# A change to a kernel

A Trainium2 kernel in raw Bass. Each change is traced through the code before it is run; then its result is given, and at the end why.

## The inputs

From the reference program:

~~~python
kernel_name = 'mk_adaln_d1_jaxref_r4_2e6611'
~~~

The reference program's inputs, by name, type and shape:

~~~text
L0_attn_x: float32 [16, 512, 256]
L0_attn_qkv_w: float32 [768, 256]
L0_attn_qkv_b: float32 [768]
L0_attn_proj_w: float32 [256, 256]
L0_attn_proj_b: float32 [256]
L0_ffn_gate_kernel: float32 [256, 16]
L0_ffn_gate_bias: float32 [16]
L0_ffn_w_gate: float32 [16, 256, 128]
L0_ffn_w_up: float32 [16, 256, 128]
L0_ffn_w_down: float32 [16, 128, 256]
L0_ffn_sw_gate: float32 [256, 256]
L0_ffn_sw_up: float32 [256, 256]
L0_ffn_sw_down: float32 [256, 256]
L0_c: float32 [16, 256]
L0_wmod: float32 [256, 1536]
~~~

## The kernel

This version passes the check below. Parts that the changes do not touch are left out, as marked.

~~~python
from contextlib import ExitStack
import numpy as np
import concourse.bass as bass
from concourse import mybir
F32 = mybir.dt.float32
F32R = mybir.dt.float32r
BF16 = mybir.dt.bfloat16
ALU = mybir.AluOpType
ACT = mybir.ActivationFunctionType
AX = mybir.AxisListType
P = 128
NB, N, C = 16, 512, 256
H, HD = 16, 16
HALF = HD // 2
E, M = 16, 128
SLOTS = E + 2
TT = N // P
CT = C // P
Q4 = H // 4
LN_EPS = 1e-5
TOPK_EPS = 1e-20
ROUTE_SCALE = 2.5
GATE_MIN = 0.25
SM_SCALE = float(HD) ** -0.5
CONST_DMAS = 11
SENTINEL = -3.0e38
Q_PART = (0, 0, 1, 1, 0, 2)
K_PART = (0, 1, 0, 1, 2, 0)
GROUPS = len(Q_PART)
ROWS = GROUPS * HD
SHIFT_ROWS = 2
SA, CA, GA, GPB, SB, CB, GB = range(0, 14, 2)
MODS = 14
PAIRS = H * TT // 2
RING = PAIRS + 2
TILES = H * TT
GRP = TILES // 4
LN_STEPS = 3 * TT + 1
ROPE_STEPS = 12
PART_STEPS = 8
NORM_STEPS = 4
RT_STEPS = 32
STACK_DMAS = 2 * 2 * GROUPS
SHARED = SLOTS - E
MAX_SLOTS = range(1, 8)
EXP_GROUPS = {8: 4, 9: 3, 10: 3, 11: 3, 12: 3}
FOLDED = 2
FOLD_SLOTS = MAX_SLOTS[:-1]
ROWS_SLOT = MAX_SLOTS[-1] + 1
FOLD_STEPS = 5
LOAD_X = 3
LN1_STATS, LN1_ROWS, LN1_TURN, LN1_SPLIT = 9, 10, 11, 12
TAIL = 13
VW = HD + 1
def build(nc, x, cT, wmod, wqkv, qkb, vb, pw, pb, gk, gb, wffn, cosT, sinT, ident_in, tri_in, out):
    ctx = ExitStack()
    with ctx:
        def sb(name, shape, dt=F32):
            return ctx.enter_context(nc.sbuf_tensor(name, shape, dt))
        def sem(name):
            return ctx.enter_context(nc.semaphore(name))
# ... lines 62 to 70 left out
        ident = sb("ident", [P, P])
# ... lines 72 to 91 left out
        hf = sb("hf", [P, CT, N])
# ... lines 93 to 106 left out
        cd = nc.dram_tensor("combine_rows", [E, N], F32, kind="Internal").ap()
        S4 = ctx.enter_context(nc.psum_tensor("S4", [P, 4, N], F32))
        S = [S4[:, i, :] for i in range(4)]
        G = ctx.enter_context(nc.psum_tensor("G", [P, N], F32))
        U = ctx.enter_context(nc.psum_tensor("U", [P, N], F32))
        Y = [ctx.enter_context(nc.psum_tensor(f"Y{i}", [P, N], F32)) for i in range(2)]
        O = S[3]
# ... lines 114 to 136 left out
        rs_ = cut(5, 4 * TT)
# ... lines 138 to 148 left out
        def upper(ap):
            return ap.bitcast(BF16)[:, 1::2]
# ... lines 151 to 162 left out
        s_ht1, s_ht2 = sem("s_ht1"), sem("s_ht2")
        s_he1, s_he2 = sem("s_he1"), sem("s_he2")
# ... lines 165 to 175 left out
        s_rd = sem("s_rd")
# ... lines 177 to 185 left out
        s_at = sem("s_at")
        s_rs = sem("s_rs")
        s_lg = sem("s_lg")
        s_la = sem("s_la")
        s_rt = sem("s_rt")
        s_ct = sem("s_ct")
        s_ce = sem("s_ce")
# ... lines 193 to 202 left out
        s_yt = sem("s_yt")
        s_ya = sem("s_ya")
        s_out = sem("s_out")
        s_x2 = sem("s_x2")
        def later(b):
            return not isinstance(b, int) or b > 0
# ... lines 209 to 231 left out
        ring_act, ring_dve = by_act.count(True), by_act.count(False)
        steps_of_folds = FOLD_STEPS * len(FOLD_SLOTS)
        def maxima_of(e):
            own = [item for item in ring_of[e] if item not in folded.get(e, [])]
            return own[0:2] + [("fold", e - 1)] * (e - 1 in folded) + own[2:]
# ... lines 237 to 251 left out
        def _(sp):
# ... lines 253 to 260 left out
            def shift_rows(b, half):
                sp.wait_ge(s_rd, ring_dve * b + nth[ring_at[("rows", half)]])
                for part in range(SHIFT_ROWS):
                    dst = qs[ROWS + part:ROWS + part + 1, half * 8:half * 8 + 8, :] \
                        .rearrange("o h n -> o (h n)").rearrange("o (r q) -> o r q", q=P)
                    sp.dma_start(dst, mT[:, half, part, :]).then_inc(s_mrow[half], 16)
# ... lines 267 to 289 left out
            def store(f):
                sp.wait_ge(s_ya, 2 * f + 4)
                sp.nop(nofuse=True)
                sp.dma_start(out_t[f], x2[:, :, :]).then_inc(s_out, 16)
# ... lines 294 to 313 left out
            def iteration(b, first=False, last=False):
                f = b - 1
                for e in range(0 if first else 1, SLOTS):
                    if e == rows_slot[0] + 1:
                        shift_rows(b, 0)
                    if e == rows_slot[1] + 1:
                        shift_rows(b, 1)
                    if first:
                        if e >= 2:
                            sp.wait_ge(s_wlo, 2 * (e - 1))
                        sp.dma_start(stage[e % 2][:, 0:768], wffn[e]).then_inc(s_stage[e % 2], 16)
                    elif 3 <= e + 1 < E:
                        load_cb(f, e + 1)
                    if e == LOAD_X and not last:
                        load_x_ln(b, first)
                    if e == LN1_TURN:
                        load_x_res(b, last)
                    if e == TAIL and not last:
                        stack(b + 1, 0)
                    if e == TAIL + 2 and not last:
                        stack(b + 1, 1)
                combine_rows(b)
                if not first:
                    store(f)
                keep_residual(b, first)
# ... lines 339 to 341 left out
            for dst, src in ((c_raw.rearrange("p (c b) -> p c b", c=CT), cT.rearrange("(c p) b -> p c b", p=P)),
# ... lines 343 to 347 left out
                             (qkb_s[:, :], qkb), (pb_s[:, :], pb), (pw_s[:, :, :], pw)):
                sp.dma_start(dst, src).then_inc(s_const, 16)
            stack(0, 0)
            stack(0, 1)
# ... lines 352 to 372 left out
            def in_low(f, e):
                pool.wait_ge(s_ih, SLOTS * f + e + 1)
                if e or later(f):
                    pool.wait_ge(s_dn, SLOTS * f + e)
                pool.tensor_tensor(in_lo[:, :], ff[:, e % 2, :], in_hi[:, :].bitcast(F32),
                                   ALU.subtract).then_inc(s_fp, 1)
            def remainders(n, t, which):
                for r in range(2):
                    k = PART_STEPS * n + 4 * t + 2 * which + r
                    pool.wait_ge(s_pa, k + 1)
                    dst = rope_a[r] if which == 0 else parts[t][:, 2, r, :]
                    pool.tensor_tensor(dst, rope_a[r], parts[t][:, which, r, :], ALU.subtract).then_inc(s_pp, 1)
            def rstd(n, s_ln, ve, r, s_r):
                pool.wait_ge(s_ln, LN_STEPS * n + 2 * TT + 1)
                pool.tensor_tensor(r[:, :], ve[:, :], mhalf[:, :], ALU.pow).then_inc(s_r, 1)
            def h_low(b):
                for c in range(CT):
                    pool.wait_ge(s_hh2, 2 * b + c + 1)
                    pool.tensor_tensor(h_lo[:, c, :], hf[:, c, :], h_hi[:, c, :].bitcast(F32),
                                       ALU.subtract).then_inc(s_hs2, 1)
# ... lines 393 to 401 left out
            def iteration(b, first=False, last=False):
                f = b - 1
                for e in range(0 if first else 1, SLOTS):
                    if first:
                        weights_lo(e)
                    if e == SLOTS - 1:
                        h_low(b)
                    if not first:
                        combine(f, e)
                    if not last:
                        if e == LN1_ROWS:
                            rstd(b + 1, s_ln1, ve1, rstd1, s_rstd1)
                        if e == TAIL:
                            remainders(b + 1, 0, 0)
                        if e == TAIL + 2:
                            remainders(b + 1, 1, 1)
                    if not first:
                        in_low(f, e)
                    if not last:
                        if e == TAIL:
                            remainders(b + 1, 0, 1)
                        if e == TAIL + 1:
                            remainders(b + 1, 1, 0)
                    if e == TAIL + 1:
                        rstd(b, s_ln2, ve2, rstd2, s_rstd2)
                combine(b, 0)
                in_low(b, 0)
# ... lines 429 to 441 left out
        def _(act):
            def mod(b, k):
                return modB[:, bass.ds(b * MODS + k, 1)]
            def gate_tanh(f, e):
                act.wait_ge(s_g, SLOTS * f + e + 1)
                if e >= 2 or later(f):
                    act.wait_ge(s_fp, 2 * SLOTS * f + 2 * e - 2)
                act.activation(ff[:, e % 2, :], G[:, :], ACT.Tanh, scale=0.5).then_inc(s_th, 1)
            def in_high(f, e):
                act.wait_ge(s_fd, 2 * SLOTS * f + 2 * e + 2)
                if e or later(f):
                    act.wait_ge(s_dn, SLOTS * f + e)
                act.activation(in_hi[:, :], ff[:, e % 2, :], ACT.Copy).then_inc(s_ih, 1)
            def copy_pair(b, e, j):
                slot = FOLD_SLOTS.index(e)
                i = ring_at[folded[e][j]]
                act.wait_ge(s_smx, RING * b + i + 1)
                if slot >= 2:
                    act.wait_ge(s_fo, steps_of_folds * b + FOLD_STEPS * (slot - 2) + 1)
                lo = 0 if i % 2 == 0 else 2
                act.activation(tiles_b[slot % 2][:, 2 * j:2 * j + 2, :], S4[:, lo:lo + 2, :],
                               ACT.Copy).then_inc(s_ra, 1)
            def exp_group(b, g):
                for j in range(4):
                    s = 4 * g + j
                    act.wait_ge(s_st, TILES * b + s + 1)
                    if j == 0 and g >= 2:
                        act.wait_ge(s_pv, GRP * b + g - 1)
                    act.activation(pt[:, g % 2, j, :], S[s % 3], ACT.Exp, scale=SM_SCALE).then_inc(s_ex, 1)
            def h_evac(n, banks, s_ht, s_he, scale, bias):
                for c in range(CT):
                    act.wait_ge(s_ht, 2 * n + 2)
                    act.activation(hf[:, c, :], banks[c], ACT.Identity, scale=mod(n, scale + c),
                                   bias=mod(n, bias + c)).then_inc(s_he, 1)
            def part_copies(n, t, which):
                for r in range(2):
                    if which == 0:
                        act.wait_ge(s_rope, ROPE_STEPS * n + 6 * t + 3 * (r + 1))
                    else:
                        act.wait_ge(s_pp, PART_STEPS * n + 4 * t + r + 1)
                    act.activation(parts[t][:, which, r, :], rope_a[r], ACT.Copy).then_inc(s_pa, 1)
            def proj_evac(b):
                for c in range(CT):
                    act.wait_ge(s_pj, 2 * b + c + 1)
                    act.activation(hf[:, c, :], S[2 + c], ACT.Identity, scale=mod(b, GA + c),
                                   bias=mod(b, GPB + c)).then_inc(s_ae, 1)
            def logits_copy(b):
                act.wait_ge(s_lg, 2 * b + 1)
                act.copy(nrm[0:E, :], S[2][0:E, :]).then_inc(s_la, 1)
            def router_tanh(b):
                act.wait_ge(s_lg, 2 * b + 2)
                if later(b):
                    act.wait_ge(s_rt, RT_STEPS * b)
                act.activation(rv[:, :, :].rearrange("p t e -> p (t e)"), S[3][:, 0:TT * E], ACT.Tanh,
                               scale=0.5).then_inc(s_la, 1)
            def combine_copy(f):
                act.wait_ge(s_ct, f + 1)
                act.copy(nrm[0:E, :], S[0][0:E, :]).then_inc(s_ce, 1)
            def y_evac(f):
                act.wait_ge(s_dn, SLOTS * (f + 1))
                for c in range(CT):
                    act.activation(hf[:, c, :], Y[c][:, :], ACT.Copy, scale=mod(f, GB + c)).then_inc(s_ye, 1)
            def h_high(b, first):
                act.wait_ge(s_he2, 2 * b + 2)
                if not first:
                    act.wait_ge(s_u, SLOTS * b)
                for c in range(CT):
                    act.activation(h_hi[:, c, :], hf[:, c, :], ACT.Copy).then_inc(s_hh2, 1)
            def weights_hi(e):
                act.wait_ge(s_stage[e % 2], 16 * (e // 2 + 1))
                st = stage[e % 2]
                act.activation(wgu_hi[:, e, :, :, :].rearrange("p a c m -> p (a c m)"), st[:, 0:512],
                               ACT.Copy).then_inc(s_whi, 1)
                act.activation(wd_hi[:, e, :], st[:, 512:768], ACT.Copy).then_inc(s_whi, 1)
            def iteration(b, first=False, last=False):
                f = b - 1
                for e in range(0 if first else 1, SLOTS):
                    if e == LN1_TURN and not last:
                        h_evac(b + 1, (G[:, :], U[:, :]), s_ht1, s_he1, CA, SA)
                    gs = groups_of.get(e, [])
                    if e == LN1_TURN:
                        for g in gs[0:1]:
                            exp_group(b, g)
                    if first:
                        weights_hi(e)
                    else:
                        gate_tanh(f, e)
                    for j in range(len(folded.get(e, []))):
                        copy_pair(b, e, j)
                    for g in gs[1:3] if e == LN1_TURN else gs[0:3]:
                        exp_group(b, g)
                    if e == TAIL and not last:
                        part_copies(b + 1, 0, 0)
                    if e == TAIL + 2 and not last:
                        part_copies(b + 1, 1, 1)
                    if e == TAIL + 3:
                        logits_copy(b)
                    if e == SLOTS - 1:
                        h_high(b, first)
                        combine_copy(b)
                        gate_tanh(b, 0)
                    if not first:
                        in_high(f, e)
                    for g in gs[3:]:
                        exp_group(b, g)
                    if e == TAIL:
                        if not last:
                            part_copies(b + 1, 0, 1)
                        proj_evac(b)
                    if e == TAIL + 1 and not last:
                        part_copies(b + 1, 1, 0)
                    if e == TAIL + 2:
                        h_evac(b, S[2:4], s_ht2, s_he2, CB, SB)
                    if e == TAIL + 3:
                        router_tanh(b)
                if not first:
                    y_evac(f)
                in_high(b, 0)
            act.wait_ge(s_const, 16 * CONST_DMAS)
            act.activation(c_tanh, c_raw, ACT.Tanh, scale=0.5).then_inc(s_cact, 1)
            act.wait_ge(s_pre, PRE_STEPS)
# ... lines 563 to 575 left out
        def _(pe):
            def split_mm(out_ap, w_hi, w_lo, x_hi, x_lo, first, last):
                pe.matmul(out_ap, w_hi, x_hi, start=first, stop=False)
                pe.matmul(out_ap, w_hi, x_lo, start=False, stop=False)
                return pe.matmul(out_ap, w_lo, upper(x_hi), start=False, stop=last)
            def gate(f, e, turned=False):
                if e == 0:
                    pe.wait_ge(s_hs2, 2 * f + 2)
                if e or later(f):
                    pe.wait_ge(s_fd, 2 * SLOTS * f + 2 * e - 1)
                if e == LN1_TURN and turned:
                    pe.wait_ge(s_he1, 2 * f + 6)
                for c in range(CT):
                    mm = split_mm(G[:, :], wgu_hi[:, e, 0, c, :], wgu_lo[:, e, 0, c, :],
                                  h_hi[:, c, :], h_lo[:, c, :], c == 0, c == CT - 1)
                mm.then_inc(s_g, 1)
            def up(f, e):
                if e or later(f):
                    pe.wait_ge(s_fd, 2 * SLOTS * f + 2 * e)
                for c in range(CT):
                    mm = split_mm(U[:, :], wgu_hi[:, e, 1, c, :], wgu_lo[:, e, 1, c, :],
                                  h_hi[:, c, :], h_lo[:, c, :], c == 0, c == CT - 1)
                mm.then_inc(s_u, 1)
            def down(f, e, halves=range(CT)):
                for c in halves:
                    if c == 0:
                        pe.wait_ge(s_ih, SLOTS * f + e + 1)
                        pe.wait_ge(s_fp, 2 * SLOTS * f + 2 * e + 2)
                    mm = split_mm(Y[c][:, :], wd_hi[:, e, c * P:(c + 1) * P], wd_lo[:, e, c * P:(c + 1) * P],
                                  in_hi[:, :], in_lo[:, :], e == 0, e == SLOTS - 1)
                    if c == CT - 1:
                        mm.then_inc(s_dn, 1)
            def max_item(b, item):
                kind, k = item
                i = ring_at[item]
                banks = (S[0], S[1]) if i % 2 == 0 else (S[2], S[3])
                if i >= 2:
                    if by_act[i - 2]:
                        pe.wait_ge(s_ra, ring_act * b + nth[i - 2])
                    else:
                        pe.wait_ge(s_rd, ring_dve * b + nth[i - 2])
                elif i == 0:
                    pe.wait_ge(s_stk, 16 * STACK_DMAS * (b + 1))
                    pe.wait_ge(s_vb, TT * (b + 1))
                    if later(b):
                        pe.wait_ge(s_ce, b)
                elif later(b):
                    pe.wait_ge(s_ya, 2 * b)
                if kind == "pair":
                    for j in range(2):
                        h, q = divmod(2 * k + j, TT)
                        mm = pe.matmul(banks[j], qs[0:ROWS, h, q * P:(q + 1) * P], ks[0:ROWS, h, :],
                                       start=True, stop=True)
                    mm.then_inc(s_smx, 1)
                else:
                    pe.wait_ge(s_mm, 4 * b + 2 * k + 2)
                    for part in range(2):
                        mm = pe.transpose(banks[1].bitcast(BF16)[0:32, part * P:(part + 1) * P],
                                          m12[:, k, part, :], ident_b[:, :])
                    mm.then_inc(s_smx, 1)
            def scores_times_v(b, g):
                quad, kt = divmod(g, TT)
                if g == 0:
                    pe.wait_ge(s_mrow[0], 32 * b + 32)
                    pe.wait_ge(s_rd, ring_dve * (b + 1) - 1)
                if quad == 2 and kt == 0:
                    pe.wait_ge(s_mrow[1], 32 * b + 32)
                for j in range(4):
                    s, h = 4 * g + j, 4 * quad + j
                    if s >= 3:
                        pe.wait_ge(s_ex, TILES * b + s - 2)
                    pe.matmul(S[s % 3], ks[0:ROWS + SHIFT_ROWS, h, kt * P:(kt + 1) * P],
                              qs[0:ROWS + SHIFT_ROWS, h, :], start=True, stop=True).then_inc(s_st, 1)
                    if g and j % 2:
                        times_v(b, g - 1, range(j - 1, j + 1))
            def times_v(b, g, heads=range(4)):
                quad, kt = divmod(g, TT)
                if g == 0 and 0 in heads:
                    pe.wait_ge(s_rd, ring_dve * (b + 1))
                if kt == 0 and quad and 0 in heads:
                    pe.wait_ge(s_nm, NORM_STEPS * Q4 * b + NORM_STEPS * (quad - 1) + 1)
# ... lines 657 to 661 left out
                if 3 in heads:
                    mm.then_inc(s_pv, 1)
            def h_transposes(src, banks, s_ht):
                for c in range(CT):
                    for t in range(TT):
                        mm = pe.transpose(banks[c][:, t * P:(t + 1) * P], src[:, t, c * P:(c + 1) * P], ident[:, :])
                    mm.then_inc(s_ht, 1)
            def qk(n, t):
                if t == 0:
                    pe.wait_ge(s_hs1, 4 * n + 4)
                else:
                    pe.wait_ge(s_rope, ROPE_STEPS * n + 6)
                for r in range(2):
                    col = (2 * t + r) * P
                    for c in range(CT):
                        mm = split_mm(S[r], wqkv_hi[:, c, col:col + P], wqkv_lo[:, c, col:col + P],
                                      h1_hi[:, c, :], h1_lo[:, c, :], c == 0, c == CT - 1)
                    mm.then_inc(s_qk, 1)
            def v_proj(n):
                pe.wait_ge(s_rope, ROPE_STEPS * n + 12)
                for t in range(TT):
                    o = S[t // 2][:, (t % 2) * C:(t % 2 + 1) * C]
                    tok = slice(t * P, (t + 1) * P)
                    for c in range(CT):
                        pe.matmul(o, h1_hi[:, c, tok], wqkv_hi[:, c, 2 * C:], start=(c == 0), stop=False)
                        pe.matmul(o, h1_lo[:, c, tok], wqkv_hi[:, c, 2 * C:], start=False, stop=False)
                        mm = pe.matmul(o, upper(h1_hi[:, c, tok]), wqkv_lo[:, c, 2 * C:],
                                       start=False, stop=(c == CT - 1))
                    if t % 2:
                        mm.then_inc(s_v, 1)
            def projection(b):
                pe.wait_ge(s_nm, NORM_STEPS * Q4 * (b + 1))
                for c in range(CT):
                    for quad in range(Q4):
                        mm = pe.matmul(S[2 + c], pw_s[:, quad, c * P:(c + 1) * P], on[:, quad, :],
                                       start=(quad == 0), stop=(quad == Q4 - 1))
                    mm.then_inc(s_pj, 1)
            def back_transposes(src, s_t):
                for t in range(TT):
                    for c in range(CT):
                        o = (t % 2) * C + c * P
                        mm = pe.transpose(S[2 + t // 2][:, o:o + P], src[:, c, t * P:(t + 1) * P], ident[:, :])
                    if t % 2:
                        mm.then_inc(s_t, 1)
            def logits(b):
                pe.wait_ge(s_he2, 2 * b + 2)
                for c in range(CT):
                    mm = pe.matmul(S[2][0:E, :], gk_s[:, c, :], hf[:, c, :], start=(c == 0), stop=(c == CT - 1))
                mm.then_inc(s_lg, 1)
            def logit_transposes(b):
                pe.wait_ge(s_la, 2 * b + 1)
                pe.nop(nofuse=True)
                for t in range(TT):
                    mm = pe.transpose(S[3][:, t * E:(t + 1) * E], nrm[0:E, t * P:(t + 1) * P], ident[0:E, 0:E])
                mm.then_inc(s_lg, 1)
            def combine_transposes(f):
                pe.wait_ge(s_rt, RT_STEPS * (f + 1))
                for t in range(TT):
                    mm = pe.transpose(S[0][0:E, t * P:(t + 1) * P], comb[:, t, :], ident[:, :])
                mm.then_inc(s_ct, 1)
            def iteration(b, first=False, last=False):
                f = b - 1
                for e in range(0 if first else 1, SLOTS):
# ... lines 725 to 743 left out
                            qk(b + 1, 0)
                    if e == TAIL + 1 and not last:
                        qk(b + 1, 1)
                    if e == TAIL + 2 and not last:
                        v_proj(b + 1)
                    if e == TAIL + 3:
                        logits(b)
                    if not first:
                        up(f, e)
                    if e == TAIL + 3:
                        logit_transposes(b)
                    for item in items[1:2]:
                        max_item(b, item)
                    for g in gs[1:2]:
                        scores_times_v(b, g)
                    if not first:
                        down(f, e - 1, range(CT)[0:1])
                    for item in items[2:3]:
                        max_item(b, item)
                    for g in gs[2:3]:
                        scores_times_v(b, g)
# ... lines 765 to 771 left out
                        projection(b)
                    if e == TAIL + 1:
                        pe.wait_ge(s_ae, 2 * b + 2)
                        back_transposes(hf, s_at)
                    if e == TAIL + 2:
                        pe.wait_ge(s_ln2, LN_STEPS * (b + 1))
                        h_transposes(hft, S[2:4], s_ht2)
                if not last:
                    pe.wait_ge(s_vb, TT * (b + 2))
                combine_transposes(b)
                gate(b, 0)
                up(b, 0)
                if not first:
                    down(f, SLOTS - 1)
                    y_back(f, 2 * b + 2)
            def y_back(f, router_reads):
                pe.wait_ge(s_la, router_reads)
                pe.wait_ge(s_ye, 2 * f + 2)
                back_transposes(hf, s_yt)
            pe.wait_ge(s_wmod, 16)
            pe.wait_ge(s_pre, SILU_STEPS)
            for k in range(6 * CT):
                for c in range(CT):
                    mm = pe.matmul(S[2][:, k * NB:(k + 1) * NB], wmod_v[:, c, k * P:(k + 1) * P],
                                   c_silu[:, c * NB:(c + 1) * NB], start=(c == 0), stop=(c == CT - 1))
            mm.then_inc(s_modp, 1)
            pe.wait_ge(s_ln1, LN_STEPS)
            h_transposes(xa, S[0:2], s_ht1)
# ... lines 800 to 810 left out
                up(f, e)
                down(f, e - 1)
            down(f, SLOTS - 1)
            y_back(f, 2 * NB)
        @block.vector
        def _(dve):
            def gated(f, e):
                dve.wait_ge(s_th, SLOTS * f + e + 1)
                dve.scalar_tensor_tensor(ff[:, e % 2, :], ff[:, e % 2, :], 1.0, G[:, :], ALU.add,
                                         ALU.mult).then_inc(s_fd, 1)
            def times_up(f, e):
                dve.wait_ge(s_u, SLOTS * f + e + 1)
                dve.wait_ge(s_fp, 2 * SLOTS * f + 2 * e + 1)
                dve.tensor_tensor(ff[:, e % 2, :], ff[:, e % 2, :], U[:, :], ALU.mult).then_inc(s_fd, 1)
            def max_item(b, item):
                kind, k = item
                if kind == "fold":
                    return fold(b, k)
                i = ring_at[item]
                lo = 0 if i % 2 == 0 else 2
                dve.wait_ge(s_smx, RING * b + i + 1)
                if kind == "rows":
                    src = S[lo + 1].bitcast(BF16)[0:32, 0:2 * P]
                    dve.tensor_copy(mT[:, k, :, :].rearrange("r a q -> r (a q)"), src).then_inc(s_rd, 1)
                    return
                dve.tensor_reduce(mx[:, 2 * k:2 * k + 2], S4[:, lo:lo + 2, :], AX.X, ALU.max,
                                  negate=True).then_inc(s_rd, 1)
                for half in range(2):
                    if half_done[half] == item:
                        dve.wait_ge(s_rd, ring_dve * b + nth[i])
                        split_maxima(b, half)
            def fold(b, e):
                slot = FOLD_SLOTS.index(e)
                k = steps_of_folds * b + FOLD_STEPS * slot
                src = tiles_b[slot % 2]
                dve.wait_ge(s_ra, ring_act * b + FOLDED * (slot + 1))
                for step, dst in enumerate(folds):
                    n = N >> step + 1
                    if step:
                        dve.wait_ge(s_fo, k + step)
                    dve.tensor_tensor(dst, src[:, :, 0:n], src[:, :, n:2 * n], ALU.max).then_inc(s_fo, 1)
                    src = dst
                dve.wait_ge(s_fo, k + len(folds))
                first = folded[e][0][1]
                dve.tensor_reduce(mx[:, 2 * first:2 * (first + FOLDED)], src, AX.X, ALU.max,
                                  negate=True).then_inc(s_fo, 1)
                for half in range(2):
                    if half_done[half] == ("fold", e):
                        dve.wait_ge(s_fo, k + FOLD_STEPS)
                        split_maxima(b, half)
            def split_maxima(b, half):
                m = mx[:, 32 * half:32 * half + 32]
                dve.tensor_copy(m12[:, half, 0, :], m).then_inc(s_mm, 1)
                dve.wait_ge(s_mm, 4 * b + 2 * half + 1)
                dve.tensor_tensor(m12[:, half, 1, :], m, m12[:, half, 0, :], ALU.subtract).then_inc(s_mm, 1)
# ... lines 866 to 883 left out
            def ln_stats(n, st, mv, ve, s_ln):
                for t in range(TT):
                    dve.bn_stats(st[:, t, :], xa[:, t, :]).then_inc(s_ln, 1)
                for t in range(TT):
                    dve.wait_ge(s_ln, LN_STEPS * n + TT)
                    dve.nop(nofuse=True)
                    dve.bn_aggr(mv[:, t, :], st[:, t, :]).then_inc(s_ln, 1)
                dve.wait_ge(s_ln, LN_STEPS * n + 2 * TT)
                dve.tensor_scalar(ve[:, :], mv[:, :, 1], LN_EPS, None, ALU.add).then_inc(s_ln, 1)
            def ln_rows(n, dst, mv, r, s_ln, s_r):
                dve.wait_ge(s_r, n + 1)
                for t in range(TT):
                    dve.tensor_scalar(dst[:, t, :], xa[:, t, :], mv[:, t, 0:1], r[:, t:t + 1],
                                      ALU.subtract, ALU.mult).then_inc(s_ln, 1)
            def split_h1(n):
                for c in range(CT):
                    dve.wait_ge(s_he1, 2 * n + c + 1)
                    dve.tensor_copy(h1_hi[:, c, :], hf[:, c, :]).then_inc(s_hs1, 1)
                for c in range(CT):
                    dve.wait_ge(s_hs1, 4 * n + c + 1)
                    dve.tensor_tensor(h1_lo[:, c, :], hf[:, c, :], h1_hi[:, c, :].bitcast(F32),
                                      ALU.subtract).then_inc(s_hs1, 1)
            def rope(n, t):
                b0, b1 = qkb_s[:, 2 * t:2 * t + 1], qkb_s[:, 2 * t + 1:2 * t + 2]
                k = 6 * t
                for r in range(2):
                    c0, c1, op = ((cos_s, sin_s, ALU.subtract), (sin_s, cos_s, ALU.add))[r]
                    dve.wait_ge(s_qk, 4 * n + 2 * t + 1)
                    if t:
                        dve.wait_ge(s_pp, PART_STEPS * n + 3 + r)
                    dve.scalar_tensor_tensor(rope_a[r], S[0], b0, c0[:, :], ALU.add,
                                             ALU.mult).then_inc(s_rope, 1)
                    dve.wait_ge(s_qk, 4 * n + 2 * t + 2)
                    if k:
                        dve.wait_ge(s_rope, ROPE_STEPS * n + k)
                    elif later(n):
                        dve.wait_ge(s_nm, NORM_STEPS * Q4 * n)
                    dve.scalar_tensor_tensor(rope_b, S[1], b1, c1[:, :], ALU.add,
                                             ALU.mult).then_inc(s_rope, 1)
                    dve.wait_ge(s_rope, ROPE_STEPS * n + k + 2)
                    dve.tensor_tensor(rope_a[r], rope_a[r], rope_b, op).then_inc(s_rope, 1)
                    k += 3
            def v_bias(n):
                for t in range(TT):
                    dve.wait_ge(s_v, 2 * n + t // 2 + 1)
                    dve.tensor_tensor(v_heads[t][:, :, 0:HD],
                                      S[t // 2][:, (t % 2) * C:(t % 2 + 1) * C].rearrange("p (h d) -> p h d", h=H),
                                      vb_s[:, :].rearrange("p (h d) -> p h d", h=H), ALU.add).then_inc(s_vb, 1)
            def add_y(f):
                x2f = x2[:, :, :].rearrange("p t c -> p (t c)")
                dve.wait_ge(s_x2, 16 * f + 16)
                for i in range(2):
                    dve.wait_ge(s_yt, 2 * f + i + 1)
                    dve.tensor_tensor(x2f[:, i * N:(i + 1) * N], S[2 + i], x2f[:, i * N:(i + 1) * N],
                                      ALU.add).then_inc(s_ya, 1)
            def residual(b):
                xaf = xa[:, :, :].rearrange("p t c -> p (t c)")
                dve.wait_ge(s_xres, 16 * b + 16)
                for i in range(2):
                    dve.wait_ge(s_at, 2 * b + i + 1)
                    dve.tensor_tensor(xaf[:, i * N:(i + 1) * N], S[2 + i], xaf[:, i * N:(i + 1) * N],
                                      ALU.add).then_inc(s_rs, 1)
            def router(b):
                done = 0
                def count(ins):
                    nonlocal done
                    ins.then_inc(s_rt, 1)
                    done += 1
                def step(ins):
                    count(ins)
                    dve.wait_ge(s_rt, RT_STEPS * b + done)
                count(dve.memset(rw[:, :, E:E + 4], SENTINEL))
                dve.wait_ge(s_la, 2 * b + 2)
                step(dve.tensor_scalar(rv[:, :, :], rv[:, :, :], 0.5, 0.5, ALU.mult, ALU.add))
                step(dve.tensor_tensor(rv[:, :, :], rv[:, :, :],
                                       gb_s[:, :].unsqueeze(1).broadcast_to([P, TT, E]), ALU.add))
                v4 = rv[:, :, :].rearrange("p t (g k) -> p (t g) k", k=4)
                p2, q2 = rp, rq
                count(dve.tensor_tensor(p2, v4[:, :, 0:2], v4[:, :, 2:4], ALU.max))
                step(dve.tensor_tensor(q2, v4[:, :, 0:2], v4[:, :, 2:4], ALU.min))
                top, mid, low, gs, rank = (rs_[:, i, :] for i in range(5))
                count(dve.tensor_tensor(top, p2[:, :, 0], p2[:, :, 1], ALU.max))
                count(dve.tensor_tensor(mid, p2[:, :, 0], p2[:, :, 1], ALU.min))
                step(dve.tensor_tensor(low, q2[:, :, 0], q2[:, :, 1], ALU.max))
                step(dve.tensor_tensor(mid, mid, low, ALU.max))
                step(dve.tensor_tensor(gs, top, mid, ALU.add))
                gs3 = gs.rearrange("p (t g) -> p t g", g=4)
                other = gs3.unsqueeze(2).broadcast_to([P, TT, 4, 4])
                own = gs3.unsqueeze(3).broadcast_to([P, TT, 4, 4])
                gt = rk[:, 0, :].rearrange("p (t a b) -> p t a b", a=4, b=4)
                eq = rk[:, 1, :].rearrange("p (t a b) -> p t a b", a=4, b=4)
                count(dve.tensor_tensor(gt, other, own, ALU.is_gt))
                step(dve.tensor_tensor(eq, other, own, ALU.is_equal))
                eq2 = rk[:, 1, :].rearrange("p (t a) -> p t a", t=TT)
                step(dve.tensor_tensor(eq2, eq2, tri[:, :].unsqueeze(1).broadcast_to([P, TT, 16]), ALU.mult))
                step(dve.tensor_tensor(rk[:, 0, :], rk[:, 0, :], rk[:, 1, :], ALU.add))
                step(dve.tensor_reduce(rank, rk[:, 0, :].rearrange("p (a b) -> p a b", b=4), AX.X, ALU.add))
                step(dve.tensor_scalar(rank, rank, 1.5, None, ALU.is_lt))
                step(dve.tensor_tensor(rw[:, :, 0:E].rearrange("p t (g k) -> p t g k", k=4),
                                       rv[:, :, :].rearrange("p t (g k) -> p t g k", k=4),
                                       rank.rearrange("p (t g) -> p t g", g=4).unsqueeze(3)
                                       .broadcast_to([P, TT, 4, 4]), ALU.mult))
                dve.nop(nofuse=True)
                for t in range(TT):
                    count(dve.max(r8[:, t, :], rw[:, t, 0:E]))
                dve.wait_ge(s_rt, RT_STEPS * b + done)
                step(dve.memset(r8[:, :, 4:8], SENTINEL))
                dve.nop(nofuse=True)
                for t in range(TT):
                    count(dve.match_replace(rr[:, t, :], r8[:, t, :], rw[:, t, :], -SENTINEL))
                dve.wait_ge(s_rt, RT_STEPS * b + done)
                step(dve.tensor_tensor(rsel[:, :, :], rr[:, :, 0:E], rw[:, :, 0:E], ALU.not_equal))
                step(dve.tensor_tensor(rsel[:, :, :], rsel[:, :, :], rw[:, :, 0:E], ALU.mult))
                step(dve.tensor_reduce(rsum[:, 0, :], rsel[:, :, :], AX.X, ALU.add))
                step(dve.tensor_scalar(rsum[:, 1, :], rsum[:, 0, :], TOPK_EPS, None, ALU.add))
                step(dve.reciprocal(rsum[:, 2, :], rsum[:, 1, :]))
                step(dve.scalar_tensor_tensor(comb[:, :, :], rsel[:, :, :], 0.5 * ROUTE_SCALE,
                                              rsum[:, 2, :].unsqueeze(2).broadcast_to([P, TT, E]),
                                              ALU.mult, ALU.mult))
                assert done == RT_STEPS, done
            def iteration(b, first=False, last=False):
                f = b - 1
                for e in range(0 if first else 1, SLOTS):
                    items = ring_of.get(e, [])
                    gs = groups_of.get(e, [])
                    early = [g // 4 - 1 for g in gs[0:1] if g and g % 4 == 0]
                    late = [g // 4 - 1 for g in gs[1:] if g % 4 == 0]
                    if not first:
                        gated(f, e)
                    work = maxima_of(e) if e in ring_of else []
                    for item in work[0:1]:
                        max_item(b, item)
                    if e == LN1_SPLIT and not last:
                        split_h1(b + 1)
                    for quad in early:
                        norm(b, quad)
                    if e == TAIL:
                        norm(b, Q4 - 1)
                        if not last:
                            rope(b + 1, 0)
                    if e == TAIL + 2:
                        ln_rows(b, hft, mv2, rstd2, s_ln2, s_rstd2)
                        if not last:
                            v_bias(b + 1)
                    if not first:
                        times_up(f, e)
                    for item in work[1:]:
                        max_item(b, item)
                    for quad in late:
                        norm(b, quad)
                    if not last:
                        if e == LN1_STATS:
                            dve.wait_ge(s_xln, 16 * b + 32)
                            ln_stats(b + 1, st1, mv1, ve1, s_ln1)
                        if e == LN1_ROWS:
                            ln_rows(b + 1, xa, mv1, rstd1, s_ln1, s_rstd1)
                    if e == TAIL + 1:
                        if not last:
                            rope(b + 1, 1)
                        residual(b)
                        dve.wait_ge(s_rs, 2 * b + 2)
                        ln_stats(b, st2, mv2, ve2, s_ln2)
                    if e == TAIL + 3:
                        router(b)
                gated(b, 0)
                times_up(b, 0)
                if first:
                    dve.nop(nofuse=True).then_inc(s_ya, 2)
                else:
                    add_y(f)
            pre = [0]
            def step(ins):
                ins.then_inc(s_pre, 1)
                pre[0] += 1
                dve.wait_ge(s_pre, pre[0])
# ... lines 1059 to 1103 left out
SILU_STEPS = 7
PRE_STEPS = SILU_STEPS + 2 + 6 + 10 + 1
# ... lines 1106 to 1113 left out
    def cols(w):
        return w.reshape(C, 2, M).transpose(1, 0, 2)
    gate = np.concatenate([cols(a["L0_ffn_sw_gate"]), a["L0_ffn_w_gate"]])
    up = np.concatenate([cols(a["L0_ffn_sw_up"]), a["L0_ffn_w_up"]])
    gu = np.stack([gate, up], 1).reshape(SLOTS, 2, CT, P, M).transpose(0, 3, 1, 2, 4).reshape(SLOTS, P, 4 * M)
    down = np.concatenate([a["L0_ffn_sw_down"].reshape(2, M, C), a["L0_ffn_w_down"]])
# ... lines 1120 to 1129 left out
def kernel(**inputs):
# ... lines 1131 to 1134 left out
    args = {k: nc.dram_tensor(k, v.shape, F32, kind="ExternalInput").ap() for k, v in arrays.items()}
    out = nc.dram_tensor("out", (NB, N, C), F32, kind="ExternalOutput").ap()
# ... lines 1137 to 1140 left out
~~~

## The check

Each version is built for the chip and then run in the instruction-level simulator with its race detector on. The run must end, and the outputs must be finite and agree with the reference within bounds. A version can fail by a data race, a semaphore race, a deadlock, NaN or inf, wrong values, a read of memory that it has not written, or a refusal by the build. The simulator fills memory that was never written with NaN and refuses most reads of bytes that still belong to an earlier tile.

## Change 1, to the kernel above

~~~diff
--- before.py
+++ after.py
@@ -458,7 +458,7 @@
                 act.wait_ge(s_smx, RING * b + i + 1)
                 if slot >= 2:
                     act.wait_ge(s_fo, steps_of_folds * b + FOLD_STEPS * (slot - 2) + 1)
-                lo = 0 if i % 2 == 0 else 2
+                lo = 2 if i % 2 == 0 else 0
                 act.activation(tiles_b[slot % 2][:, 2 * j:2 * j + 2, :], S4[:, lo:lo + 2, :],
                                ACT.Copy).then_inc(s_ra, 1)
             def exp_group(b, g):
@@ -534,14 +534,14 @@
                         part_copies(b + 1, 0, 0)
                     if e == TAIL + 2 and not last:
                         part_copies(b + 1, 1, 1)
+                    if e == TAIL + 2:
+                        h_evac(b, S[2:4], s_ht2, s_he2, CB, SB)
+                    if e == SLOTS - 1:
+                        h_high(b, first)
+                    if not first:
+                        in_high(f, e)
                     if e == TAIL + 3:
                         logits_copy(b)
-                    if e == SLOTS - 1:
-                        h_high(b, first)
-                        combine_copy(b)
-                        gate_tanh(b, 0)
-                    if not first:
-                        in_high(f, e)
                     for g in gs[3:]:
                         exp_group(b, g)
                     if e == TAIL:
@@ -550,12 +550,12 @@
                         proj_evac(b)
                     if e == TAIL + 1 and not last:
                         part_copies(b + 1, 1, 0)
-                    if e == TAIL + 2:
-                        h_evac(b, S[2:4], s_ht2, s_he2, CB, SB)
                     if e == TAIL + 3:
                         router_tanh(b)
                 if not first:
                     y_evac(f)
+                gate_tanh(b, 0)
+                combine_copy(b)
                 in_high(b, 0)
             act.wait_ge(s_const, 16 * CONST_DMAS)
             act.activation(c_tanh, c_raw, ACT.Tanh, scale=0.5).then_inc(s_cact, 1)
@@ -608,7 +608,7 @@
             def max_item(b, item):
                 kind, k = item
                 i = ring_at[item]
-                banks = (S[0], S[1]) if i % 2 == 0 else (S[2], S[3])
+                banks = (S[2], S[3]) if i % 2 == 0 else (S[0], S[1])
                 if i >= 2:
                     if by_act[i - 2]:
                         pe.wait_ge(s_ra, ring_act * b + nth[i - 2])
@@ -616,11 +616,11 @@
                         pe.wait_ge(s_rd, ring_dve * b + nth[i - 2])
                 elif i == 0:
                     pe.wait_ge(s_stk, 16 * STACK_DMAS * (b + 1))
+                else:
                     pe.wait_ge(s_vb, TT * (b + 1))
                     if later(b):
                         pe.wait_ge(s_ce, b)
-                elif later(b):
-                    pe.wait_ge(s_ya, 2 * b)
+                        pe.wait_ge(s_ya, 2 * b)
                 if kind == "pair":
                     for j in range(2):
                         h, q = divmod(2 * k + j, TT)
@@ -630,20 +630,22 @@
                 else:
                     pe.wait_ge(s_mm, 4 * b + 2 * k + 2)
                     for part in range(2):
-                        mm = pe.transpose(banks[1].bitcast(BF16)[0:32, part * P:(part + 1) * P],
+                        mm = pe.transpose(S[3].bitcast(BF16)[0:32, part * P:(part + 1) * P],
                                           m12[:, k, part, :], ident_b[:, :])
                     mm.then_inc(s_smx, 1)
             def scores_times_v(b, g):
                 quad, kt = divmod(g, TT)
                 if g == 0:
                     pe.wait_ge(s_mrow[0], 32 * b + 32)
-                    pe.wait_ge(s_rd, ring_dve * (b + 1) - 1)
+                    pe.wait_ge(s_rd, ring_dve * (b + 1) - 2)
                 if quad == 2 and kt == 0:
                     pe.wait_ge(s_mrow[1], 32 * b + 32)
                 for j in range(4):
                     s, h = 4 * g + j, 4 * quad + j
                     if s >= 3:
                         pe.wait_ge(s_ex, TILES * b + s - 2)
+                    elif s == 2:
+                        pe.wait_ge(s_rd, ring_dve * (b + 1) - 1)
                     pe.matmul(S[s % 3], ks[0:ROWS + SHIFT_ROWS, h, kt * P:(kt + 1) * P],
                               qs[0:ROWS + SHIFT_ROWS, h, :], start=True, stop=True).then_inc(s_st, 1)
                     if g and j % 2:
@@ -696,11 +698,11 @@
                         mm = pe.matmul(S[2 + c], pw_s[:, quad, c * P:(c + 1) * P], on[:, quad, :],
                                        start=(quad == 0), stop=(quad == Q4 - 1))
                     mm.then_inc(s_pj, 1)
-            def back_transposes(src, s_t):
+            def back_transposes(src, banks, s_t):
                 for t in range(TT):
                     for c in range(CT):
                         o = (t % 2) * C + c * P
-                        mm = pe.transpose(S[2 + t // 2][:, o:o + P], src[:, c, t * P:(t + 1) * P], ident[:, :])
+                        mm = pe.transpose(banks[t // 2][:, o:o + P], src[:, c, t * P:(t + 1) * P], ident[:, :])
                     if t % 2:
                         mm.then_inc(s_t, 1)
             def logits(b):
@@ -744,20 +746,18 @@
                             qk(b + 1, 0)
                     if e == TAIL + 1 and not last:
                         qk(b + 1, 1)
+                    if not first:
+                        up(f, e)
                     if e == TAIL + 2 and not last:
                         v_proj(b + 1)
-                    if e == TAIL + 3:
-                        logits(b)
-                    if not first:
-                        up(f, e)
-                    if e == TAIL + 3:
-                        logit_transposes(b)
                     for item in items[1:2]:
                         max_item(b, item)
                     for g in gs[1:2]:
                         scores_times_v(b, g)
                     if not first:
                         down(f, e - 1, range(CT)[0:1])
+                    if e == TAIL + 3:
+                        logits(b)
                     for item in items[2:3]:
                         max_item(b, item)
                     for g in gs[2:3]:
@@ -772,22 +772,25 @@
                         projection(b)
                     if e == TAIL + 1:
                         pe.wait_ge(s_ae, 2 * b + 2)
-                        back_transposes(hf, s_at)
+                        back_transposes(hf, S[2:4], s_at)
                     if e == TAIL + 2:
                         pe.wait_ge(s_ln2, LN_STEPS * (b + 1))
                         h_transposes(hft, S[2:4], s_ht2)
+                    if e == TAIL + 3:
+                        logit_transposes(b)
+                if not first:
+                    down(f, SLOTS - 1)
+                gate(b, 0)
                 if not last:
                     pe.wait_ge(s_vb, TT * (b + 2))
                 combine_transposes(b)
-                gate(b, 0)
                 up(b, 0)
                 if not first:
-                    down(f, SLOTS - 1)
-                    y_back(f, 2 * b + 2)
-            def y_back(f, router_reads):
-                pe.wait_ge(s_la, router_reads)
+                    y_back(f, b + 1)
+            def y_back(f, combines):
+                pe.wait_ge(s_ce, combines)
                 pe.wait_ge(s_ye, 2 * f + 2)
-                back_transposes(hf, s_yt)
+                back_transposes(hf, S[0:2], s_yt)
             pe.wait_ge(s_wmod, 16)
             pe.wait_ge(s_pre, SILU_STEPS)
             for k in range(6 * CT):
@@ -811,7 +814,7 @@
                 up(f, e)
                 down(f, e - 1)
             down(f, SLOTS - 1)
-            y_back(f, 2 * NB)
+            y_back(f, NB)
         @block.vector
         def _(dve):
             def gated(f, e):
@@ -827,10 +830,10 @@
                 if kind == "fold":
                     return fold(b, k)
                 i = ring_at[item]
-                lo = 0 if i % 2 == 0 else 2
+                lo = 2 if i % 2 == 0 else 0
                 dve.wait_ge(s_smx, RING * b + i + 1)
                 if kind == "rows":
-                    src = S[lo + 1].bitcast(BF16)[0:32, 0:2 * P]
+                    src = S[3].bitcast(BF16)[0:32, 0:2 * P]
                     dve.tensor_copy(mT[:, k, :, :].rearrange("r a q -> r (a q)"), src).then_inc(s_rd, 1)
                     return
                 dve.tensor_reduce(mx[:, 2 * k:2 * k + 2], S4[:, lo:lo + 2, :], AX.X, ALU.max,
@@ -934,7 +937,7 @@
                 dve.wait_ge(s_x2, 16 * f + 16)
                 for i in range(2):
                     dve.wait_ge(s_yt, 2 * f + i + 1)
-                    dve.tensor_tensor(x2f[:, i * N:(i + 1) * N], S[2 + i], x2f[:, i * N:(i + 1) * N],
+                    dve.tensor_tensor(x2f[:, i * N:(i + 1) * N], S[i], x2f[:, i * N:(i + 1) * N],
                                       ALU.add).then_inc(s_ya, 1)
             def residual(b):
                 xaf = xa[:, :, :].rearrange("p t c -> p (t c)")
@@ -943,15 +946,18 @@
                     dve.wait_ge(s_at, 2 * b + i + 1)
                     dve.tensor_tensor(xaf[:, i * N:(i + 1) * N], S[2 + i], xaf[:, i * N:(i + 1) * N],
                                       ALU.add).then_inc(s_rs, 1)
-            def router(b):
-                done = 0
-                def count(ins):
-                    nonlocal done
-                    ins.then_inc(s_rt, 1)
-                    done += 1
+            top, mid, low, gs, rank = (rs_[:, i, :] for i in range(5))
+            done = [0]
+            def count(ins):
+                ins.then_inc(s_rt, 1)
+                done[0] += 1
+            def router_step(b, ins):
+                count(ins)
+                dve.wait_ge(s_rt, RT_STEPS * b + done[0])
+            def group_scores(b):
+                done[0] = 0
                 def step(ins):
-                    count(ins)
-                    dve.wait_ge(s_rt, RT_STEPS * b + done)
+                    router_step(b, ins)
                 count(dve.memset(rw[:, :, E:E + 4], SENTINEL))
                 dve.wait_ge(s_la, 2 * b + 2)
                 step(dve.tensor_scalar(rv[:, :, :], rv[:, :, :], 0.5, 0.5, ALU.mult, ALU.add))
@@ -961,12 +967,15 @@
                 p2, q2 = rp, rq
                 count(dve.tensor_tensor(p2, v4[:, :, 0:2], v4[:, :, 2:4], ALU.max))
                 step(dve.tensor_tensor(q2, v4[:, :, 0:2], v4[:, :, 2:4], ALU.min))
-                top, mid, low, gs, rank = (rs_[:, i, :] for i in range(5))
                 count(dve.tensor_tensor(top, p2[:, :, 0], p2[:, :, 1], ALU.max))
                 count(dve.tensor_tensor(mid, p2[:, :, 0], p2[:, :, 1], ALU.min))
                 step(dve.tensor_tensor(low, q2[:, :, 0], q2[:, :, 1], ALU.max))
                 step(dve.tensor_tensor(mid, mid, low, ALU.max))
                 step(dve.tensor_tensor(gs, top, mid, ALU.add))
+            def group_ranks(b):
+                def step(ins):
+                    router_step(b, ins)
+                dve.wait_ge(s_rt, RT_STEPS * b + done[0])
                 gs3 = gs.rearrange("p (t g) -> p t g", g=4)
                 other = gs3.unsqueeze(2).broadcast_to([P, TT, 4, 4])
                 own = gs3.unsqueeze(3).broadcast_to([P, TT, 4, 4])
@@ -983,15 +992,19 @@
                                        rv[:, :, :].rearrange("p t (g k) -> p t g k", k=4),
                                        rank.rearrange("p (t g) -> p t g", g=4).unsqueeze(3)
                                        .broadcast_to([P, TT, 4, 4]), ALU.mult))
+            def pick_experts(b):
+                def step(ins):
+                    router_step(b, ins)
+                dve.wait_ge(s_rt, RT_STEPS * b + done[0])
                 dve.nop(nofuse=True)
                 for t in range(TT):
                     count(dve.max(r8[:, t, :], rw[:, t, 0:E]))
-                dve.wait_ge(s_rt, RT_STEPS * b + done)
+                dve.wait_ge(s_rt, RT_STEPS * b + done[0])
                 step(dve.memset(r8[:, :, 4:8], SENTINEL))
                 dve.nop(nofuse=True)
                 for t in range(TT):
                     count(dve.match_replace(rr[:, t, :], r8[:, t, :], rw[:, t, :], -SENTINEL))
-                dve.wait_ge(s_rt, RT_STEPS * b + done)
+                dve.wait_ge(s_rt, RT_STEPS * b + done[0])
                 step(dve.tensor_tensor(rsel[:, :, :], rr[:, :, 0:E], rw[:, :, 0:E], ALU.not_equal))
                 step(dve.tensor_tensor(rsel[:, :, :], rsel[:, :, :], rw[:, :, 0:E], ALU.mult))
                 step(dve.tensor_reduce(rsum[:, 0, :], rsel[:, :, :], AX.X, ALU.add))
@@ -1000,7 +1013,7 @@
                 step(dve.scalar_tensor_tensor(comb[:, :, :], rsel[:, :, :], 0.5 * ROUTE_SCALE,
                                               rsum[:, 2, :].unsqueeze(2).broadcast_to([P, TT, E]),
                                               ALU.mult, ALU.mult))
-                assert done == RT_STEPS, done
+                assert done[0] == RT_STEPS, done
             def iteration(b, first=False, last=False):
                 f = b - 1
                 for e in range(0 if first else 1, SLOTS):
@@ -1023,10 +1036,12 @@
                             rope(b + 1, 0)
                     if e == TAIL + 2:
                         ln_rows(b, hft, mv2, rstd2, s_ln2, s_rstd2)
-                        if not last:
-                            v_bias(b + 1)
+                    if e == SLOTS - 1:
+                        group_ranks(b)
                     if not first:
                         times_up(f, e)
+                    if e == TAIL + 2 and not last:
+                        v_bias(b + 1)
                     for item in work[1:]:
                         max_item(b, item)
                     for quad in late:
@@ -1044,7 +1059,8 @@
                         dve.wait_ge(s_rs, 2 * b + 2)
                         ln_stats(b, st2, mv2, ve2, s_ln2)
                     if e == TAIL + 3:
-                        router(b)
+                        group_scores(b)
+                pick_experts(b)
                 gated(b, 0)
                 times_up(b, 0)
                 if first:
~~~

### Trace

1. The diff, in order.
 - ACT `copy_pair`: PSUM pair flips, so even `i` reads S[2],S[3] and odd `i` reads S[0],S[1].
 - ACT `iteration`: `h_evac(b)` moves before `in_high`; `h_high`, then `in_high`, then `logits_copy`. `gate_tanh(b, 0)` and `combine_copy(b)` move behind `y_evac(f)`.
 - PE `max_item`: banks flip; i=0 keeps only `s_stk`; i=1 takes `s_vb`, `s_ce`, `s_ya`; rows transposes always go to S[3].
 - PE `scores_times_v`: `s_rd` minus 2 at g=0, minus 1 at s=2.
 - `back_transposes` takes banks. `up`, `v_proj`, `logits`, `logit_transposes`, `down`, `gate(b,0)` are reordered. `y_back` waits on `s_ce` and uses S[0:2].
 - DVE: bank flip, rows from S[3], `add_y` from S[i], router in three parts, `v_bias` after `times_up`.

2. Ring start. Does i=0 overwrite live data in S[2],S[3]? In iteration b-1 their last readers are `logits_copy` (S[2]) and `router_tanh` (S[3]). DVE waits `s_la` for 2(b-1)+2 inside `group_scores`; the last router step brings `s_rt` to 32b; PE waits `RT_STEPS * (f + 1)` = 32b in `combine_transposes(b-1)`. Both reads are therefore finished before i=0. For b=0 the old content is the modulation matmuls; `stack(0)` data comes through rope, which comes through `h_evac` with `modB`, so the S[2] reading precedes `s_stk`. Closed, apart from the unprinted `stack` waits.

3. i=1 writes S[0],S[1]. Readers: `v_bias(b)` (`s_vb` 4(b+1)), `combine_copy(b-1)` (`s_ce` b), `add_y` (`s_ya` 2b). After iteration 0 the nop gives 2; every later `add_y` gives 2, so at b=1 the value is 2 and at b=15 it is 30. All waits can be met by DVE and ACT work of the previous iteration.

4. Rows. RING=34, so indices are 0..33. The old `s_rd` minus 1 at g=0, followed by the full count before O=S[3], fits rows half 1 at i=33 with only S[3] used. Now i=33 waits on item 31 (S[0],S[1]) yet writes S[3], used by item 32. Is item 32 read? The transpose waits `s_mm` 4b+4; `split_maxima(b,1)` comes after the half-done item's `s_rd` wait on the in-order DVE queue. If item 32 is the last pair of half 1, its read is complete. Rows half 0 is another matter: at an even index S[3] is its own bank; at an odd index it would meet item i-1. `ring_at` is in left-out lines, so the index cannot be read. Nothing printed shows it odd; this stays an open risk.

5. Scores. FOLD_SLOTS are 1..6, so the final items belong to DVE: 12 ACT items, 22 DVE items. For S[0],S[1] item 31 must be read: 22(b+1)-2 counts items up to 31 if 32 and 33 follow. For S[2] item 32: minus 1. S[3] waits for the full count in `times_v`. Consistent with the placement of step 4.

6. PE/ACT/DVE order at e=15. PE: `up(f,15)`, `v_proj`, `down(f,14)`, then `h_transposes` after `s_ln2`. DVE gives `s_ln2` in `ln_rows` before `times_up(f,15)`. ACT waits in `h_evac` before `in_high(f,15)`; that is needed only by `down(f,15)` at e=16. `v_bias` behind `times_up` waits only on `s_v`, already issued. No cycle. The hf write follows `back_transposes(hf)`, through residual, statistics and `s_ht2`.

7. e=16. PE: `up(f,16)`, half of `down(f,15)`, `logits`, then `logit_transposes` waiting `s_la` 2b+1. ACT: `in_high(f,16)` waits `s_fd` 36f+34 from `times_up(f,16)`, which DVE issues before `group_scores`; then `logits_copy`, then `router_tanh`. `logits` has waited `s_he2`, so S[2],S[3] are evacuated. Closed.

8. e=17 and the tail. ACT `h_high` needs `s_u` 18b from `up(f,17)`; PE reaches it first. Pool `h_low` then `combine`, giving `times_up(f,17)` its `s_fp`; `group_ranks` waits only on DVE's own `s_rt`. `in_high(f,17)` follows, then PE `down(f,17)`. `y_evac(f)` waits `s_dn` 18(f+1): it overwrites hf after `h_low`, because `down(f,17)` waits `s_fp` 36f+36 and Pool's in_low follows h_low. PE `gate(b,0)` waits `s_hs2` 2b+2 and `s_fd` 36b-1 (gated(f,17)), both ready.

9. Moved tanh. ACT now does `y_evac`, `gate_tanh(b,0)`, `combine_copy(b)`; PE does `gate(b,0)`, `combine_transposes`, `up(b,0)`, `y_back`. `gate_tanh` waits on `gate`, `combine_copy` on `s_ct` b+1, `y_back` on `s_ce` b+1. DVE finishes `pick_experts` before `gated(b,0)`, so PE's `s_rt` wait does not depend on the tanh. No cycle. The final `y_back(15, 16)` sees 16 combine copies.

10. `y_back` in S[0:2]. S[0] holds the combine rows, read under `s_ce`; S[1] was read by `v_bias(b+1)`, waited as `s_vb` 4(b+2) before `combine_transposes`. In the last iteration no `v_proj` occurs; the exp readers finished long before projection. `add_y` reads S[i] under `s_yt`. The PSUM bank rule of the Trainium skill (engines kept apart by bank and quadrant) is met by these waits.

11. Router split. `done` becomes a list reset in `group_scores`; the increments are unchanged, ending at 32 with the same assert. `group_ranks` and `pick_experts` each begin with a wait on everything counted. The Trainium skill says a same-engine read-after-write on VectorE needs a semaphore; these waits provide it. `gs` inside `iteration` is local and does not disturb the router's `gs`. Scratch is from `cut`, layout left out; between the parts DVE issues only gated and times_up work. `comb` is read on PE after the full count. In `first` the same three calls run.

12. nrm: `combine_copy` writes after `logit_transposes`, since `s_ct` is signalled by later PE work. Its DMA reader in `combine_rows` and `norm` are partly left out.

13. Weighing. Counts, banks and cross-engine order close in the printed lines. The riskiest access is the rows transpose into fixed S[3] outside its ring pair; for half 1 `pe.wait_ge(s_mm, 4 * b + 2 * k + 2)` closes it, for half 0 an even ring index would. If it failed, a race would be the form. The forecast is a pass.

Verdict before the run: it passes the check (chance of passing: 69 in 100).

### Result

The version passed the check.

## Why change 1 passed

A near version failed with a data race:

~~~text
PsumBankConflict: PSUM bank conflict (core 0): PE WRITE(S4) and the earlier Activation READ(S4) both use PSUM bank 0, partitions 0-31, and nothing orders them: the earlier instruction is Activation instruction #143 and engine PE is only synchronized with Activation instructions through #142.
Prior Instruction I-1360 : ACT TensorCopy wait:S[s_ct]>=1 out=[dt.float32@nrm_set:[[512, 16], [1, 512]]] in=[dt.float32@S4_set:[[2048, 16], [1, 512]]]  update:S[s_ce]++1
[cut]
~~~

From that version to this one:

~~~diff
--- before.py
+++ after.py
@@ -620,4 +620,5 @@
                     pe.wait_ge(s_vb, TT * (b + 1))
                     if later(b):
+                        pe.wait_ge(s_ce, b)
                         pe.wait_ge(s_ya, 2 * b)
                 if kind == "pair":
~~~

The place most easily broken is ring item i=1. After the flip, `banks = (S[2], S[3]) if i % 2 == 0 else (S[0], S[1])` makes it the first ring writer of S[0] in an iteration. `combine_copy(b-1)`, `act.copy(nrm[0:E, :], S[0][0:E, :])`, may still be reading that bank.

The line that keeps it right is `pe.wait_ge(s_ce, b)` in the i=1 branch. The near version lacked only that line. Its message names the ACT read of S4 bank 0, partitions 0-31, into `nrm`, with `s_ct>=1`. That is `combine_copy(0)`, so the pair is PE at b=1.

At b=1 the neighbouring `pe.wait_ge(s_ya, 2 * b)` asks for 2. `dve.nop(nofuse=True).then_inc(s_ya, 2)` gives that without any link to the copy. PE's other waits reach ACT only through `gate_tanh(0, 0)`, which now precedes the copy. Likely that is the #142 of the message, against #143.

From b=2 the value comes from `add_y`, behind `y_back` and its `pe.wait_ge(s_ce, combines)`. The explicit wait is thus indispensable only at b=1. The old kernel held the same wait at i=0, which then owned S[0],S[1].

The deciding rule is the message's: two engines on one PSUM bank and quadrant must be ordered. The Trainium skill's PSUM page states it too.

On a chip. No chip run of this version is shown, and a pass in the simulator leaves that open.

The trace in hindsight. The forecast was right. Step 3 decided it: it listed `s_ce` b among the waits at i=1 and saw that after iteration 0 the nop supplies `s_ya` 2. It did not say that the nop therefore does not order the copy, so that `s_ce` alone guards b=1.

One clause of step 6 is false: `in_high(f, 15)` is not needed only by `down(f, 15)`. Pool's `in_low(f, 15)` waits on the same `s_ih`, and `times_up(f, 16)` on DVE needs the `s_fp` behind it. Its conclusion stands, since `h_evac(b)` waits on nothing behind that `in_low`. Recounted: RING 34, 12 ACT and 22 DVE ring items, `s_fd` 36b-1 for `gate(b,0)`, `s_ya` 30 at b=15.

Step 13 ranked the rows transpose first, while the near failure lay at i=1. Steps 2, 4, 11 and 12 leaned on left-out lines (`stack`, `ring_at`, `cut`, `norm`, `combine_rows`). The pass settles in the simulator the half-0 index doubt of step 4 and the `nrm` doubt of step 12.

To carry over. When a ring's banks are swapped, move each bank's release waits to the item that now writes it first. Check the first repeated iteration separately where a semaphore's early count comes from a nop that stands in for real work.
